# A change to a kernel

A Trainium2 kernel in Tile for eight cores. Each change is traced through the code before it is run; then its result is given, and at the end why.

## The inputs

From the reference program:

~~~python
kernel_name = 'mk_xattn_ffn_d2_seqx_r8_277810'
~~~

The reference program's inputs, by name, type and shape, before any split over the cores:

~~~text
x: bfloat16 [8, 128, 128]
ctx_768: bfloat16 [8, 77, 96]
L0_xattn_q_w: bfloat16 [128, 128]
L0_xattn_q_b: bfloat16 [128]
L0_xattn_kv_w: bfloat16 [96, 256]
L0_xattn_kv_b: bfloat16 [256]
L0_xattn_proj_w: bfloat16 [128, 128]
L0_xattn_proj_b: bfloat16 [128]
L0_ffn_norm_scale: bfloat16 [128]
L0_ffn_wg: bfloat16 [128, 16]
L0_ffn_bg: bfloat16 [16]
L0_ffn_w1: bfloat16 [16, 128, 256]
L0_ffn_b1: bfloat16 [16, 256]
L0_ffn_w2: bfloat16 [16, 128, 128]
L0_ffn_b2: bfloat16 [16, 128]
L1_xattn_Wq: bfloat16 [128, 1024]
L1_xattn_Wk: bfloat16 [96, 1024]
L1_xattn_Wv: bfloat16 [96, 1024]
L1_xattn_Wo: bfloat16 [1024, 128]
L1_xattn_bo: bfloat16 [128]
L1_ffn_Wr: bfloat16 [128, 8]
L1_ffn_br: bfloat16 [8]
L1_ffn_W1: bfloat16 [8, 128, 512]
L1_ffn_b1: bfloat16 [8, 512]
L1_ffn_W2: bfloat16 [8, 512, 128]
L1_ffn_b2: bfloat16 [8, 128]
~~~

## The kernel

This version passes the check below. Lines that stand in the diff are not repeated here, as marked.

~~~python
# ... lines 1 to 6 stand in the diff
ALU = mybir.AluOpType
AX = mybir.AxisListType
# ... lines 9 to 42 stand in the diff
        tc.psum_pool(name="ps", bufs=8) as pp,
# ... lines 44 to 114 stand in the diff
            else:
# ... lines 116 to 354 stand in the diff
        PE.transpose(xt3_ps[:], xf3[:], identf[:])
        xT3 = wp.tile([128, 128], BF, name="xT3")
        DVE.tensor_copy(xT3[:], xt3_ps[:])
# ... lines 358 to 398 stand in the diff
                    PE.matmul(t[:, e % 4, :], r[:, c, :], W2[:, e, c, :], start=False, stop=(e % 4 == 3 and c == 3))
            if hf == 0:
                ACT.copy(yb[:, 0:4, :], t[:])
            else:
                DVE.tensor_copy(yb[:, 4:6, :], t[:, 0:2, :])
                ACT.copy(yb[:, 6:8, :], t[:, 2:4, :])
            for e in range(4 * hf, 4 * hf + 4):
                PE.matmul(fin[:], D[:, e, :], yb[:, e, :], start=(e == 0), stop=(e == 7))
        mine = wp.tile([128, 128], BF, name="mine")
        DVE.scalar_tensor_tensor(mine[:], fin[:], gate[:], x3[:], op0=ALU.mult, op1=ALU.add)
        every = wp.tile([128, 8, 128], BF, name="every")
        with tc.collective(replica_groups=[list(range(8))], shared_outs=[every[:]], sems=1) as cc:
            (recv,) = cc.sems
            cc.remote_dma_broadcast_einops(every[:], mine[:], remote_sem=recv, repeat="R p f -> S p R f")
            cc.wait_inc(recv, 16, acquire=[every[:]])
        SP.dma_start(out=outs[0][:, :, :].rearrange("r p f -> p r f"), in_=every[:])
~~~

## The check

Each version is built for the chip and then run in the instruction-level simulator with its race detector on. The run must end, and the outputs must be finite and agree with the reference within bounds. A version can fail by a data race, a semaphore race, a deadlock, NaN or inf, wrong values, a read of memory that it has not written, or a refusal by the build. The simulator fills memory that was never written with NaN and refuses most reads of bytes that still belong to an earlier tile. Tile gives a tile its slot at its first write; tiles of one tag take their slots in the order in which the code first writes them, while other ready work may be reordered; a deadlock over slots is found when the kernel is built.

## Change 1, to the kernel above

~~~diff
--- before.py
+++ after.py
@@ -1,6 +1,6 @@
 import ml_dtypes
 import numpy as np
-from concourse import mybir
+from concourse import bass, mybir
 BF = mybir.dt.bfloat16
 F32 = mybir.dt.float32
 AF = mybir.ActivationFunctionType
@@ -9,34 +9,53 @@
 NH = 16
 NK = 77
 HM = NH * NK
-HMP = 1280
-NB = 10
 EPS = 1e-5
 GROUPS = [(0, 6), (6, 11), (11, 16)]
-BLKS = [(0, 4), (4, 8), (8, 10)]
+C16_HSEL = 0
+C16_ESEL = HM
+C16_ROW0 = C16_ESEL + 128
+C16_SELA = C16_ROW0 + 128
+C16_SELB = C16_SELA + 512
+C16_HEX = C16_SELB + 512
+C16_N = C16_HEX + 1024
 def input_shard_spec():
     cores = ("core_a", "core_b", "hbm")
     return {"x": (cores, None, None), "ctx_768": (cores, None, None)}
 def _consts():
     bf = ml_dtypes.bfloat16
-    f = np.arange(HMP)
-    head = np.where(f < HM, f // NK, -1)
-    hsel = (head[None, :] == np.arange(NH)[:, None]).astype(np.float32)
-    hselT = hsel.T.reshape(NB, 128, NH).transpose(1, 0, 2)
     p = np.arange(128)
-    mask = (p[:, None] // 8 == np.arange(NH)[None, :]).astype(np.float32)
-    esel = 0.5 * mask.T
-    c128 = np.concatenate([np.eye(128, dtype=np.float32), mask, hselT.reshape(128, NB * NH)], axis=1)
-    c16 = np.concatenate([hsel, esel], axis=1)
-    odd = (np.arange(4096) % 2).astype(np.float32)[None, :]
-    return c128.astype(bf), c16.astype(bf), odd.astype(bf)
+    ident = np.eye(128)
+    hma = np.zeros((128, 16))
+    hma[:77, :8] = 1
+    hma[77:, 8:] = 1
+    ol0 = np.zeros((128, 2, 128))
+    hst = np.zeros((128, 10, 16))
+    for c in range(8):
+        hst[:77, c, 2 * c] = 1
+        hst[77:, c, 2 * c + 1] = 1
+    for g in range(2):
+        for c in range(4):
+            ol0[26 * c:26 * c + 26, g, 64 * g + 16 * c + 8:64 * g + 16 * c + 16] = 1
+            hst[26 * c:26 * c + 26, 8 + g, 2 * (4 * g + c) + 1] = 1
+    c128 = np.concatenate([ident, hma, ol0.reshape(128, 256), hst.reshape(128, 160)], axis=1)
+    c16 = np.zeros((16, C16_N))
+    f = np.arange(HM)
+    c16[f // NK, C16_HSEL + f] = 1
+    c16[p // 8, C16_ESEL + p] = 1
+    c16[0, C16_ROW0:C16_ROW0 + 128] = 1
+    for k in range(4):
+        c16[k, C16_SELA + 128 * k:C16_SELA + 128 * k + 128] = 1
+        c16[k, C16_SELB + 128 * k:C16_SELB + 128 * k + 128] = 1
+    c16[4, C16_SELB:C16_SELB + 512] = 1
+    q = np.arange(1024)
+    c16[q // 64, C16_HEX + q] = 1
+    return c128.astype(bf), c16.astype(bf)
 def kernel(tc, ins, outs):
     nc = tc.nc
     PE, DVE, ACT, POOL, SP = nc.tensor, nc.vector, nc.scalar, nc.gpsimd, nc.sync
-    c128_np, c16_np, odd_np = _consts()
+    c128_np, c16_np = _consts()
     c128_d = nc.inline_tensor(c128_np, name="c128")
     c16_d = nc.inline_tensor(c16_np, name="c16")
-    odd_d = nc.inline_tensor(odd_np, name="oddrow")
     with (
         tc.sbuf_pool(name="cst", bufs=1) as cp,
         tc.sbuf_pool(name="wk", bufs=1) as wp,
@@ -44,71 +63,92 @@
     ):
         def ps(shape, dt=F32):
             return pp.tile(shape, dt, name="ps", tag="ps")
+        def ct(name, shape, dt=BF):
+            return cp.tile(shape, dt, name=name)
         def load(eng, name, shape, src, dt=BF):
-            t = cp.tile(shape, dt, name=name)
+            t = ct(name, shape, dt)
             eng.dma_start(out=t[:], in_=src)
+            return t
+        def zeros(eng, name, shape):
+            t = ct(name, shape)
+            flat = t[:]
+            if len(shape) == 3:
+                flat = flat.rearrange("p a b -> p (a b)")
+            eng.memset(flat.bitcast(F32), 0.0)
             return t
         x_sb = load(SP, "x_sb", [128, 128], ins["x"][0, :, :])
         ctx_sb = load(ACT, "ctx_sb", [NK, 96], ins["ctx_768"][0, :, :])
-        c128 = load(SP, "c128_sb", [128, 128 + 16 + NB * NH], c128_d[:, :])
-        kvw = load(ACT, "kvw", [96, 256], ins["L0_xattn_kv_w"][:, :])
+        c128 = load(SP, "c128_sb", [128, 560], c128_d[:, :])
+        kvw = ct("kvw", [97, 256])
+        ACT.dma_start(out=kvw[0:96, :], in_=ins["L0_xattn_kv_w"][:, :])
+        ACT.dma_start(out=kvw[96:97, :], in_=ins["L0_xattn_kv_b"][:].unsqueeze(0))
+        cz = zeros(DVE, "cz", [128, C16_N])
+        kX = zeros(DVE, "kX", [97, 2176])
+        cZ = zeros(DVE, "cZ", [97, 206])
+        cL = zeros(DVE, "cL", [97, 182])
+        nm0 = zeros(DVE, "nm0", [128, 128])
+        nm1 = zeros(DVE, "nm1", [128, 128])
+        Vd0 = zeros(DVE, "Vd0", [128, 1152])
+        oD0 = zeros(DVE, "oD0", [128, 1152])
+        VL0 = zeros(DVE, "VL0", [104, 384])
+        ones = ct("ones", [128, 4090])
+        POOL.memset(ones[:].bitcast(F32), 0.0)
+        POOL.memset(ones[0:8, :], 1.0)
         qw = load(SP, "qw", [128, 128], ins["L0_xattn_q_w"][:, :])
-        def row(eng, name, ap, n):
-            return load(eng, name, [1, n], ap)
-        kvb = row(ACT, "kvb", ins["L0_xattn_kv_b"][:].unsqueeze(0), 256)
-        qb = row(SP, "qb", ins["L0_xattn_q_b"][:].unsqueeze(0), 128)
-        c16 = load(SP, "c16_sb", [16, HMP + 128], c16_d[:, :])
+        qbc = load(SP, "qbc", [128, 1], ins["L0_xattn_q_b"][:].unsqueeze(1))
+        SP.dma_start(out=cz[0:16, :], in_=c16_d[:, :])
         pw = load(SP, "pw", [128, 128], ins["L0_xattn_proj_w"][:, :])
-        pb = row(SP, "pb", ins["L0_xattn_proj_b"][:].unsqueeze(0), 128)
-        nsc = row(SP, "nsc", ins["L0_ffn_norm_scale"][:].unsqueeze(0), 128)
+        pbB = load(SP, "pbB", [128, 128], ins["L0_xattn_proj_b"][:].partition_broadcast(128))
         wg = load(SP, "wg", [128, 16], ins["L0_ffn_wg"][:, :])
-        bg = row(SP, "bg", ins["L0_ffn_bg"][:].unsqueeze(0), 16)
+        nsc = load(SP, "nsc", [128, 1], ins["L0_ffn_norm_scale"][:].unsqueeze(1))
+        bgB = load(SP, "bgB", [128, 16], ins["L0_ffn_bg"][:].partition_broadcast(128))
         w1 = load(SP, "w1", [128, 16, 256], ins["L0_ffn_w1"][:, :, :].rearrange("e h i -> h e i"))
-        b1a = cp.tile([2, 4096], BF, name="b1a")
-        SP.dma_start(out=b1a[0:1, :], in_=ins["L0_ffn_b1"][:, :].flatten().unsqueeze(0))
-        SP.dma_start(out=b1a[1:2, :], in_=odd_d[:, :])
-        w2 = load(SP, "w2", [128, 16, 128], ins["L0_ffn_w2"][:, :, :].rearrange("e (q j) h -> (e q) j h", q=8))
-        b2 = load(SP, "b2", [16, 128], ins["L0_ffn_b2"][:, :])
+        b1flat = ins["L0_ffn_b1"][:, :].flatten()
+        for k in range(4):
+            SP.dma_start(out=ones[k:k + 1, :], in_=b1flat[2 * k:2 * k + 4090].unsqueeze(0))
         Wk = load(SP, "Wk", [96, 1024], ins["L1_xattn_Wk"][:, :])
         Wq = load(SP, "Wq", [128, 1024], ins["L1_xattn_Wq"][:, :])
+        w2 = load(SP, "w2", [128, 16, 128], ins["L0_ffn_w2"][:, :, :].rearrange("e (q j) h -> (e q) j h", q=8))
+        b2z = zeros(POOL, "b2z", [128, 128])
+        SP.dma_start(out=b2z[0:16, :], in_=ins["L0_ffn_b2"][:, :])
         Wv = load(SP, "Wv", [96, 1024], ins["L1_xattn_Wv"][:, :])
         Wo = load(SP, "Wo", [128, 8, 128], ins["L1_xattn_Wo"][:, :].rearrange("(c p) h -> p c h", p=128))
-        bo = row(SP, "bo", ins["L1_xattn_bo"][:].unsqueeze(0), 128)
+        boB = load(SP, "boB", [128, 128], ins["L1_xattn_bo"][:].partition_broadcast(128))
         wr = load(SP, "wr", [128, 8], ins["L1_ffn_Wr"][:, :])
-        br = row(SP, "br", ins["L1_ffn_br"][:].unsqueeze(0), 8)
+        brB = load(SP, "brB", [128, 8], ins["L1_ffn_br"][:].partition_broadcast(128))
         W1 = load(SP, "W1", [128, 8, 512], ins["L1_ffn_W1"][:, :, :].rearrange("e h f -> h e f"))
         b1e = load(SP, "b1e", [8, 512], ins["L1_ffn_b1"][:, :])
-        b1r = row(SP, "b1r", ins["L1_ffn_b1"][:, :].flatten().unsqueeze(0), 4096)
-        b2r = row(SP, "b2r", ins["L1_ffn_b2"][:, :].flatten().unsqueeze(0), 1024)
+        b2r = load(SP, "b2r", [1, 1024], ins["L1_ffn_b2"][:, :].flatten().unsqueeze(0))
         W2 = load(SP, "W2", [128, 8, 4, 128], ins["L1_ffn_W2"][:, :, :].rearrange("e (p c) h -> p e c h", c=4))
         ident = c128[:, 0:128]
-        mask = c128[:, 128:144]
-        hselT = c128[:, 144:144 + NB * NH].rearrange("p (b h) -> p b h", b=NB)
-        hsel = c16[:, 0:HMP]
-        esel = c16[:, HMP:HMP + 128]
-        ones = cp.tile([2, 128], BF, name="ones")
-        POOL.memset(ones[:], 1.0)
-        mhalf = cp.tile([128, 1], F32, name="mhalf")
+        hma = c128[:, 128:144]
+        oL0 = c128[:, 144:400].rearrange("p (g n) -> p g n", g=2)
+        hst = c128[:, 400:560].rearrange("p (b h) -> p b h", b=10)
+        hsel = cz[:, C16_HSEL:C16_HSEL + HM]
+        esel = cz[:, C16_ESEL:C16_ESEL + 128]
+        row0 = cz[:, C16_ROW0:C16_ROW0 + 128]
+        sels = (cz[:, C16_SELA:C16_SELA + 512], cz[:, C16_SELB:C16_SELB + 512])
+        hexp = cz[:, C16_HEX:C16_HEX + 1024]
+        ACT.preload_act_table(AF.Ln)
+        epsc = ct("epsc", [128, 1], F32)
+        DVE.memset(epsc[:], EPS)
+        mhalf = ct("mhalf", [128, 1], F32)
         POOL.memset(mhalf[:], -0.5)
-        onesf = cp.tile([1, 128], F32, name="onesf")
-        POOL.memset(onesf[:], 1.0)
-        Kx0 = cp.tile([128, HMP], BF, name="Kx0")
-        Vx0 = cp.tile([128, HMP], BF, name="Vx0")
-        POOL.memset(Kx0[:, HM:], 0.0)
-        POOL.memset(Vx0[:, HM:], 0.0)
-        identf = cp.tile([128, 128], F32, name="identf")
+        identf = ct("identf", [128, 128], F32)
         POOL.tensor_copy(identf[:], ident)
-        Kx1 = cp.tile([128, 8, 2, NK], BF, name="Kx1")
-        POOL.memset(Kx1[:], 0.0)
-        Vx1 = cp.tile([128, 8, 410], BF, name="Vx1")
-        POOL.memset(Vx1[:], 0.0)
-        A1 = cp.tile([128, HMP], BF, name="A1")
-        POOL.memset(A1[:, HM:], 0.0)
-        def layernorm(src, out, name, rms=False):
+        ge = zeros(POOL, "ge", [128, 128])
+        Kx1 = zeros(POOL, "Kx1", [128, 8 * 154])
+        VL1 = zeros(POOL, "VL1", [104, 8, 128])
+        b2p = zeros(POOL, "b2p", [128, 1024])
+        rec = zeros(POOL, "rec", [128, 128])
+        A1 = ct("A1", [128, HM])
+        def stats(src, name):
             st = wp.tile([128, 6], F32, name=name + "_st")
             DVE.bn_stats(st[:], src)
             mv = wp.tile([128, 2], F32, name=name + "_mv")
             DVE.bn_aggr(mv[:], st[:])
+            return mv
+        def rstd_pow(mv, name, rms=False):
             ve = wp.tile([128, 1], F32, name=name + "_ve")
             if rms:
                 DVE.tensor_scalar(ve[:], mv[:, 1:2], 1.0 + EPS, EPS * EPS, op0=ALU.mult, op1=ALU.add)
@@ -116,239 +156,280 @@
                 DVE.tensor_scalar(ve[:], mv[:, 1:2], EPS, None, op0=ALU.add)
             sc = wp.tile([128, 1], F32, name=name + "_rs")
             POOL.tensor_tensor(sc[:], ve[:], mhalf[:], op=ALU.pow)
+            return sc
+        def layernorm(src, out, name, rms=False):
+            mv = stats(src, name)
+            sc = rstd_pow(mv, name, rms)
             DVE.tensor_scalar(out, src, mv[:, 0:1], sc[:], op0=ALU.subtract, op1=ALU.mult)
+            return mv
+        DVE.tensor_copy(
+            kX[:].rearrange("p (h x) -> p h x", x=136)[:, :, 0:8],
+            kvw[:, 0:128].rearrange("p (h d) -> p h d", d=8),
+        )
         ct_ps = ps([96, NK], BF)
         PE.transpose(ct_ps[:], ctx_sb[:], ident[0:NK, 0:NK])
-        ctxT = cp.tile([96, NK], BF, name="ctxT")
-        ACT.copy(ctxT[:], ct_ps[:])
+        DVE.memset(cZ[96:97, 77:154], 1.0)
+        DVE.memset(cL[96:97, 78:104], 1.0)
+        ACT.copy(cZ[0:96, 77:154], ct_ps[:])
+        DVE.tensor_copy(cL[0:96, 78:104], ct_ps[:, 51:77])
+        ctxT1 = cZ[:, 77:154]
+        winA = cZ[:, 77:205]
+        winB = cZ[:, 0:128]
+        K0 = ct("K0", [128, HM])
+        for i, (h0, h1) in enumerate(GROUPS):
+            t = ps([128, h1 - h0, NK])
+            for h in range(h0, h1):
+                PE.matmul(t[:, h - h0, :], kX[:, 128 * h:128 * h + 128], ctxT1, start=(h == h0), stop=(h == h1 - 1))
+            dst, src = K0[:, h0 * NK:h1 * NK], t[:].rearrange("p h m -> p (h m)")
+            if i == 1:
+                DVE.tensor_copy(dst, src)
+            else:
+                ACT.copy(dst, src)
         xn = wp.tile([128, 128], BF, name="xn0")
         layernorm(x_sb[:], xn[:], "ln0")
-        def expand0(col, dst, eng):
-            t = ps([128, NK])
-            PE.matmul(t[:], kvw[:, col:col + 128], ctxT[:], start=True, stop=False)
-            PE.matmul(t[:], kvb[:, col:col + 128], ones[0:1, 0:NK], start=False, stop=True)
-            ts = wp.tile([128, NK], BF, name=f"kv{col}")
-            ACT.copy(ts[:], t[:])
-            eng.tensor_tensor(
-                dst[:, 0:HM].rearrange("p (h m) -> p h m", h=NH),
-                ts[:].unsqueeze(1).to_broadcast([128, NH, NK]),
-                mask.unsqueeze(2).to_broadcast([128, NH, NK]),
-                op=ALU.mult,
-            )
-        expand0(0, Kx0, DVE)
-        expand0(128, Vx0, POOL)
         xt_ps = ps([128, 128], BF)
         PE.transpose(xt_ps[:], xn[:], ident)
         xnT0 = wp.tile([128, 128], BF, name="xnT0")
         DVE.tensor_copy(xnT0[:], xt_ps[:])
         q_ps = ps([128, 128])
-        PE.matmul(q_ps[:], qw[:], xnT0[:], start=True, stop=False)
-        PE.matmul(q_ps[:], qb[:], ones[0:1, :], start=False, stop=True)
+        PE.matmul(q_ps[:], qw[:], xnT0[:], start=True, stop=True)
         qT = wp.tile([128, 128], BF, name="qT")
-        ACT.mul(qT[:], q_ps[:], 8 ** -0.5)
-        def attention_probs(lhs, K, name):
-            nm = wp.tile([128, NH], BF, name=name + "_nm")
+        DVE.tensor_scalar(qT[:], q_ps[:], qbc[:], 8 ** -0.5, op0=ALU.add, op1=ALU.mult)
+        def own(t, c):
+            return t[:, 154 * c:154 * c + 128]
+        def left(t, g):
+            return t.rearrange("p (c m) -> p c m", m=154)[:, 4 * g:4 * g + 4, 128:154]
+        def attention_probs(lhs, K, nm, name):
             for (h0, h1) in GROUPS:
-                n = (h1 - h0) * NK
                 s = ps([128, h1 - h0, NK])
                 PE.matmul(s[:].rearrange("p h m -> p (h m)"), lhs, K[:, h0 * NK:h1 * NK], start=True, stop=True)
                 DVE.tensor_reduce(nm[:, h0:h1], s[:], axis=AX.X, op=ALU.max, negate=True)
-            nt = ps([NH, 128], BF)
+            sL = ps([104, 2, 128])
+            for g in range(2):
+                PE.matmul(sL[:, g, :], left(K, g), lhs, start=(g == 0), stop=False)
+            so = []
+            for k in range(2):
+                s = ps([128, 4, 128])
+                for c in range(4):
+                    PE.matmul(s[:, c, :], own(K, 4 * k + c), lhs, start=(c == 0), stop=False)
+                so.append(s)
+            nt = ps([128, 128], BF)
             PE.transpose(nt[:], nm[:], ident)
-            nmT = wp.tile([NH, 128], BF, name=name + "_nmT")
+            nmT = wp.tile([128, 128], BF, name=name + "_nmT")
             DVE.tensor_copy(nmT[:], nt[:])
-            PT = wp.tile([128, NB, 128], BF, name=name + "_PT")
-            for (b0, b1) in BLKS:
-                s = ps([128, b1 - b0, 128])
-                for b in range(b0, b1):
-                    PE.matmul(s[:, b - b0, :], K[:, b * 128:(b + 1) * 128], lhs, start=(b == b0), stop=False)
-                for b in range(b0, b1):
-                    PE.matmul(s[:, b - b0, :], hsel[:, b * 128:(b + 1) * 128], nmT[:], start=False, stop=(b == b1 - 1))
-                ACT.activation(PT[:, b0:b1, :], s[:], AF.Exp)
-            return PT
-        PT0 = attention_probs(qT[:], Kx0, "a0")
-        Vb = cp.tile([128, NB, 144], BF, name="Vb")
-        POOL.tensor_copy(Vb[:, :, 128:144], hselT)
-        for (b0, b1) in ((0, 5), (5, 10)):
-            t = ps([128, b1 - b0, 128], BF)
-            for b in range(b0, b1):
-                PE.transpose(t[:, b - b0, :], Vx0[:, b * 128:(b + 1) * 128], ident)
-            ACT.copy(Vb[:, b0:b1, 0:128], t[:])
-        u = ps([128, 144])
-        for b in range(NB):
-            PE.matmul(u[:], PT0[:, b, :], Vb[:, b, :], start=(b == 0), stop=(b == NB - 1))
-        rc = wp.tile([128, NH], F32, name="rc0")
-        DVE.reciprocal(rc[:], u[:, 128:144])
-        o = wp.tile([128, 128], BF, name="o0")
-        DVE.tensor_tensor(
-            o[:].rearrange("p (h d) -> p h d", h=NH),
-            u[:, 0:128].rearrange("p (h d) -> p h d", h=NH),
-            rc[:].unsqueeze(2).to_broadcast([128, NH, 8]),
-            op=ALU.mult,
+            PTL = wp.tile([104, 2, 128], BF, name=name + "_PTL")
+            PT = wp.tile([128, 8, 128], BF, name=name + "_PT")
+            for g in range(2):
+                PE.matmul(sL[:, g, :], left(hsel, g), nmT[:], start=False, stop=(g == 1))
+            ACT.activation(PTL[:], sL[:], AF.Exp)
+            for k in range(2):
+                for c in range(4):
+                    PE.matmul(so[k][:, c, :], own(hsel, 4 * k + c), nmT[:], start=False, stop=(c == 3))
+                ACT.activation(PT[:, 4 * k:4 * k + 4, :], so[k][:], AF.Exp)
+            return PT, PTL
+        PT0, PTL0 = attention_probs(qT[:], K0[:], nm0, "a0")
+        DVE.tensor_copy(
+            oD0[:].rearrange("p (c x) -> p c x", x=144)[:, :, 0:16], hma.unsqueeze(1).to_broadcast([128, 8, 16])
         )
-        ot_ps = ps([128, 128], BF)
-        PE.transpose(ot_ps[:], o[:], ident)
-        oT = wp.tile([128, 128], BF, name="oT0")
-        DVE.tensor_copy(oT[:], ot_ps[:])
+        vv = kvw[:, 128:256].rearrange("p (c two d) -> p two c d", two=2, d=8)
+        vd_ps = ps([128, 2, 64])
+        PE.matmul(vd_ps[:, 0, :], winA, vv[:, 0], start=True, stop=False)
+        PE.matmul(vd_ps[:, 1, :], winB, vv[:, 1], start=False, stop=True)
+        Vd0v = Vd0[:].rearrange("p (c x) -> p c x", x=144)
+        for two in range(2):
+            ACT.copy(Vd0v[:, :, 8 * two:8 * two + 8], vd_ps[:, two, :].rearrange("p (c d) -> p c d", d=8))
+        vl_ps = ps([104, 2, 4, 8])
+        vlv = kvw[:, 128:256].rearrange("p (g c x) -> p g c x", g=2, c=4)
+        for c in range(4):
+            PE.matmul(vl_ps[:, :, c, :], cL[:, 78 - 26 * c:182 - 26 * c], vlv[:, :, c, 8:16], start=(c == 0), stop=(c == 3))
+        VL0v = VL0[:].rearrange("p (g x) -> p g x", x=192)[:, :, 0:64].rearrange("p g (c y) -> p g c y", y=16)[:, :, :, 8:16]
+        for g in range(2):
+            ACT.copy(VL0v[:, g], vl_ps[:, g])
+        xpb = wp.tile([128, 128], F32, name="xpb")
+        POOL.tensor_add(xpb[:], x_sb[:], pbB[:])
+        s_ps = ps([128, 128])
+        u_ps = ps([128, 128])
+        for g in range(2):
+            PE.matmul(s_ps[:], oL0[0:104, g, :], PTL0[:, g, :], start=(g == 0), stop=False)
+        for g in range(2):
+            PE.matmul(u_ps[:], VL0[:, 128 * g:128 * g + 128], PTL0[:, g, :], start=(g == 0), stop=False)
+        for c in range(8):
+            PE.matmul(s_ps[:], oD0[:, 128 * c:128 * c + 128], PT0[:, c, :], start=False, stop=(c == 7))
+        for c in range(8):
+            PE.matmul(u_ps[:], Vd0[:, 128 * c:128 * c + 128], PT0[:, c, :], start=False, stop=(c == 7))
+        lns = wp.tile([128, 128], F32, name="lns0")
+        ACT.activation(lns[:], s_ps[:], AF.Ln)
+        rs0 = wp.tile([128, 128], F32, name="rs0")
+        ACT.activation(rs0[:], lns[:], AF.Exp, scale=-1.0)
+        ACT.preload_act_table(AF.Sigmoid)
+        oT0 = wp.tile([128, 128], BF, name="oT0")
+        DVE.tensor_tensor(oT0[:], u_ps[:], rs0[:], op=ALU.mult)
         pr = ps([128, 128])
-        PE.matmul(pr[:], oT[:], pw[:], start=True, stop=False)
-        PE.matmul(pr[:], ones[0:1, :], pb[:], start=False, stop=True)
+        PE.matmul(pr[:], oT0[:], pw[:], start=True, stop=True)
         x1 = wp.tile([128, 128], F32, name="x1")
-        DVE.tensor_add(x1[:], pr[:], x_sb[:])
-        nsT_ps = ps([128, 1])
-        PE.matmul(nsT_ps[:], nsc[:], ones[0:1, 0:1], start=True, stop=True)
-        nsT = cp.tile([128, 1], F32, name="nsT")
-        ACT.copy(nsT[:], nsT_ps[:])
-        wgf = cp.tile([128, 16], F32, name="wgf")
+        DVE.tensor_add(x1[:], pr[:], xpb[:])
+        wgf = ct("wgf", [128, 16], F32)
         POOL.tensor_copy(wgf[:], wg[:])
-        bgf = cp.tile([1, 16], F32, name="bgf")
-        POOL.tensor_copy(bgf[:], bg[:])
+        nsf = ct("nsf", [128, 1], F32)
+        POOL.tensor_copy(nsf[:], nsc[:])
         xf = wp.tile([128, 128], F32, name="xf1")
-        layernorm(x1[:], xf[:], "ln1", rms=True)
+        mv1 = layernorm(x1[:], xf[:], "ln1", rms=True)
         xt1_ps = ps([128, 128])
         PE.transpose(xt1_ps[:], xf[:], identf[:])
         xT1 = wp.tile([128, 128], BF, name="xT1")
-        DVE.tensor_scalar(xT1[:], xt1_ps[:], nsT[:], None, op0=ALU.mult)
+        DVE.tensor_scalar(xT1[:], xt1_ps[:], nsf[:], None, op0=ALU.mult)
         xT1f = wp.tile([128, 128], F32, name="xT1f")
-        ACT.mul(xT1f[:], xt1_ps[:], nsT[:])
+        ACT.mul(xT1f[:], xt1_ps[:], nsf[:])
+        rsl = rstd_pow(mv1, "ln1b")
+        x1l = wp.tile([128, 128], F32, name="x1l")
+        POOL.tensor_scalar(x1l[:], x1[:], mv1[:, 0:1], rsl[:], op0=ALU.subtract, op1=ALU.mult)
+        POOL.tensor_add(x1l[:], x1l[:], x1[:])
+        w1v = w1[:].rearrange("h e (i j ab) -> h j ab (e i)", i=8, j=16)
+        def moe0_mm(g):
+            pab = []
+            for ab in range(2):
+                t = ps([128, 4, 128])
+                for k in range(4):
+                    PE.matmul(t[:, k, :], w1v[:, 4 * g + k, ab, :], xT1[:], start=(k == 0), stop=False)
+                o = 8 * g + ab
+                PE.matmul(t[:].rearrange("p k t -> p (k t)"), ones[:, o:o + 32 * 127 + 1:32], sels[ab], start=False, stop=True)
+                pab.append(t)
+            return pab
         lg_ps = ps([128, 16])
-        PE.matmul(lg_ps[:], xT1f[:], wgf[:], start=True, stop=False)
-        PE.matmul(lg_ps[:], onesf[:], bgf[:], start=False, stop=True)
+        PE.matmul(lg_ps[:], xT1f[:], wgf[:], start=True, stop=True)
         lg = wp.tile([128, 16], F32, name="lg0")
-        DVE.tensor_copy(lg[:], lg_ps[:])
+        DVE.tensor_add(lg[:], lg_ps[:], bgB[:])
         m8 = wp.tile([128, 8], F32, name="m8")
         DVE.max(m8[:], lg[:])
         nmx = wp.tile([128, 1], F32, name="nmx0")
         DVE.tensor_scalar(nmx[:], m8[:, 0:1], -1.0, None, op0=ALU.mult)
-        ex = wp.tile([128, 16], F32, name="ex0")
-        ACT.activation(ex[:], lg[:], AF.Exp, bias=nmx[:])
-        ge = wp.tile([128, 16], BF, name="ge0")
-        DVE.scalar_tensor_tensor(ge[:], lg[:], m8[:, 3:4], ex[:], op0=ALU.is_ge, op1=ALU.mult)
+        s1 = wp.tile([128, 16], F32, name="s1")
+        ACT.activation(s1[:], lg[:], AF.Sigmoid, bias=nmx[:])
+        s2 = wp.tile([128, 16], F32, name="s2")
+        ACT.activation(s2[:], lg[:], AF.Sigmoid, bias=m8[:, 0:1], scale=-1.0)
+        s3 = wp.tile([128, 16], F32, name="s3")
+        DVE.reciprocal(s3[:], s2[:])
+        s4 = wp.tile([128, 16], F32, name="s4")
+        DVE.tensor_mul(s4[:], s1[:], s3[:])
+        grs = wp.tile([128, 1], F32, name="grs0")
         gs = wp.tile([128, 1], F32, name="gs0")
-        DVE.reduce_sum(gs[:], ge[:], axis=AX.X)
-        grs = wp.tile([128, 1], F32, name="grs0")
+        DVE.scalar_tensor_tensor(ge[:, 0:16], lg[:], m8[:, 3:4], s4[:], op0=ALU.is_ge, op1=ALU.mult)
+        DVE.reduce_sum(gs[:], ge[:, 0:16], axis=AX.X)
         DVE.reciprocal(grs[:], gs[:])
-        gt_ps = ps([16, 128], BF)
+        gt_ps = ps([128, 128], BF)
         PE.transpose(gt_ps[:], ge[:], ident)
-        geT = wp.tile([16, 128], BF, name="geT")
+        geT = wp.tile([128, 128], BF, name="geT")
         DVE.tensor_copy(geT[:], gt_ps[:])
         G_ps = ps([128, 128])
         PE.matmul(G_ps[:], esel, geT[:], start=True, stop=True)
         G = wp.tile([128, 128], BF, name="G")
-        DVE.tensor_copy(G[:], G_ps[:])
-        w1v = w1[:].rearrange("h e (i j ab) -> h j ab (e i)", i=8, j=16)
-        b1v = b1a[:].rearrange("o (p j ab) -> o j ab p", j=16, ab=2)
+        ACT.copy(G[:], G_ps[:])
         y0 = ps([128, 128])
-        PE.matmul(y0[:], geT[:], b2[:], start=True, stop=False)
+        PE.matmul(y0[:], geT[:], b2z[:], start=True, stop=False)
+        Gb = G[:].unsqueeze(1).to_broadcast([128, 4, 128])
         for g in range(4):
-            pab = []
-            for ab in range(2):
-                t = ps([128, 4, 128])
-                for k in range(4):
-                    j = 4 * g + k
-                    PE.matmul(t[:, k, :], w1v[:, j, ab, :], xT1[:], start=(k == 0), stop=False)
-                    PE.matmul(t[:, k, :], b1v[:, j, ab, :], ones[:], start=False, stop=(k == 3))
-                pab.append(t)
-            a = wp.tile([128, 4, 128], BF, name=f"a_{g}")
+            pab = moe0_mm(g)
+            sh = [128, 4, 128]
+            def tl(n, dt=BF):
+                return wp.tile(sh, dt, name=f"{n}_{g}")
+            a, sg, u, b, b_, p, pG = tl("a"), tl("sg"), tl("u"), tl("b"), tl("bc"), tl("p"), tl("pG")
             DVE.tensor_scalar(a[:], pab[0][:], 7.0, None, op0=ALU.min)
-            th = wp.tile([128, 4, 128], BF, name=f"th_{g}")
-            ACT.activation(th[:], a[:], AF.Tanh, scale=0.851)
-            b = wp.tile([128, 4, 128], BF, name=f"b_{g}")
-            DVE.tensor_scalar(b[:], pab[1][:], 8.0, -6.0, op0=ALU.min, op1=ALU.max)
-            pr2 = wp.tile([128, 4, 128], BF, name=f"pq_{g}")
-            DVE.tensor_tensor(pr2[:], a[:], b[:], op=ALU.mult)
-            pg = wp.tile([128, 4, 128], BF, name=f"pg_{g}")
-            DVE.tensor_tensor(pg[:], pr2[:], G[:].unsqueeze(1).to_broadcast([128, 4, 128]), op=ALU.mult)
-            qg = wp.tile([128, 4, 128], BF, name=f"qg_{g}")
-            DVE.tensor_tensor(qg[:], th[:], pg[:], op=ALU.mult)
+            ACT.activation(sg[:], a[:], AF.Sigmoid, scale=1.702)
+            ACT.copy(b_[:], pab[1][:])
+            DVE.tensor_scalar(b[:], b_[:], 8.0, -6.0, op0=ALU.min, op1=ALU.max)
+            (POOL if g < 3 else DVE).tensor_tensor(p[:], b[:], Gb, op=ALU.mult)
+            DVE.tensor_tensor(u[:], a[:], sg[:], op=ALU.mult)
+            DVE.tensor_tensor(pG[:], u[:], p[:], op=ALU.mult)
             for k in range(4):
                 j = 4 * g + k
-                PE.matmul(y0[:], pg[:, k, :], w2[:, j, :], start=False, stop=False)
-            for k in range(4):
-                j = 4 * g + k
-                PE.matmul(y0[:], qg[:, k, :], w2[:, j, :], start=False, stop=(j == 15))
+                PE.matmul(y0[:], pG[:, k, :], w2[:, j, :], start=False, stop=(j == 15))
+        ACT.preload_act_table(AF.Ln)
         x2 = wp.tile([128, 128], F32, name="x2")
-        x1l = wp.tile([128, 128], F32, name="x1l")
-        layernorm(x1[:], x1l[:], "ln1b")
-        POOL.tensor_add(x1l[:], x1l[:], x1[:])
         DVE.scalar_tensor_tensor(x2[:], y0[:], grs[:], x1l[:], op0=ALU.mult, op1=ALU.add)
         wt_ps = ps([128, 8, 128], BF)
         for c in range(8):
             PE.transpose(wt_ps[:, c, :], Wq[:, c * 128:(c + 1) * 128], ident)
-        WqT = cp.tile([128, 8, 128], BF, name="WqT")
+        WqT = ct("WqT", [128, 8, 128])
         ACT.copy(WqT[:], wt_ps[:])
+        Kx1v = Kx1[:].rearrange("p (c a m) -> p c a m", c=8, a=2)
         for (c0, c1) in ((0, 6), (6, 8)):
             t = ps([128, c1 - c0, NK])
             for c in range(c0, c1):
-                PE.matmul(t[:, c - c0, :], Wk[:, c * 128:(c + 1) * 128], ctxT[:], start=(c == c0), stop=(c == c1 - 1))
-            ACT.mul(Kx1[0:64, c0:c1, 0, :], t[0:64, :, :], 0.125)
-            ACT.mul(Kx1[64:128, c0:c1, 1, :], t[64:128, :, :], 0.125)
+                PE.matmul(t[:, c - c0, :], Wk[:, c * 128:(c + 1) * 128], cZ[0:96, 77:154], start=(c == c0), stop=(c == c1 - 1))
+            ACT.mul(Kx1v[0:64, c0:c1, 0, :], t[0:64, :, :], 0.125)
+            ACT.mul(Kx1v[64:128, c0:c1, 1, :], t[64:128, :, :], 0.125)
         for (c0, c1) in ((0, 3), (3, 6), (6, 8)):
             t = ps([128, c1 - c0, 154])
             for c in range(c0, c1):
-                PE.matmul(t[:, c - c0, :], WqT[:, c, :], Kx1[:, c, :, :].rearrange("p a m -> p (a m)"), start=(c == c0), stop=(c == c1 - 1))
+                PE.matmul(t[:, c - c0, :], WqT[:, c, :], Kx1[:, 154 * c:154 * c + 154], start=(c == c0), stop=(c == c1 - 1))
             ACT.copy(A1[:, c0 * 154:c1 * 154], t[:].rearrange("p c m -> p (c m)"))
-        for (c0, c1) in ((0, 6), (6, 8)):
-            t = ps([128, c1 - c0, NK])
-            for c in range(c0, c1):
-                PE.matmul(t[:, c - c0, :], Wv[:, c * 128:(c + 1) * 128], ctxT[:], start=(c == c0), stop=(c == c1 - 1))
-            ACT.copy(Vx1[0:64, c0:c1, 128:128 + NK], t[0:64, :, :])
-            ACT.copy(Vx1[64:128, c0:c1, 128 + NK:282], t[64:128, :, :])
-        VW = cp.tile([128, NB, 128], BF, name="VW")
-        for (b0, b1) in BLKS:
-            t = ps([128, b1 - b0, 128])
-            prs = [(b, c) for b in range(b0, b1) for c in range(8) if 154 * c < 128 * b + 128 and 154 * c + 154 > 128 * b]
-            for i, (b, c) in enumerate(prs):
-                off = 128 + 128 * b - 154 * c
-                PE.matmul(t[:, b - b0, :], Vx1[:, c, off:off + 128], Wo[:, c, :], start=(i == 0), stop=(i == len(prs) - 1))
-            ACT.copy(VW[:, b0:b1, :], t[:])
+        V1 = ct("V1", [128, 8, 128])
+        Wvv = Wv[:].rearrange("p (c a d) -> p a c d", a=2, d=64)
+        for k in range(2):
+            t = ps([128, 2, 4, 64])
+            for a, win in enumerate((winA, winB)):
+                PE.matmul(t[:, a].rearrange("p c d -> p (c d)"), win[0:96, :], Wvv[:, a, 4 * k:4 * k + 4, :], start=(a == 0), stop=(a == 1))
+            ACT.copy(V1[:, 4 * k:4 * k + 4, :].rearrange("p c (a d) -> p a c d", a=2), t[:])
+        t = ps([104, 2, 4, 64])
+        for c in range(4):
+            PE.matmul(t[:, :, c, :], cL[0:96, 78 - 26 * c:182 - 26 * c], Wvv[:, 1, c:8:4, :], start=(c == 0), stop=(c == 3))
+        ACT.copy(VL1[:, :, 64:128], t[:].rearrange("p g c d -> p (g c) d"))
         xn2 = wp.tile([128, 128], BF, name="xn2")
         layernorm(x2[:], xn2[:], "ln2")
+        x2b = wp.tile([128, 128], F32, name="x2b")
+        POOL.tensor_add(x2b[:], x2[:], boB[:])
         xt2_ps = ps([128, 128], BF)
         PE.transpose(xt2_ps[:], xn2[:], ident)
         xT2 = wp.tile([128, 128], BF, name="xT2")
         DVE.tensor_copy(xT2[:], xt2_ps[:])
-        PT1 = attention_probs(xT2[:], A1, "a1")
+        PT1, PTL1 = attention_probs(xT2[:], A1[:], nm1, "a1")
         sm = ps([NH, 128])
-        for b in range(NB):
-            PE.matmul(sm[:], hselT[:, b, :], PT1[:, b, :], start=(b == 0), stop=(b == NB - 1))
-        rec = wp.tile([NH, 128], BF, name="rec1")
-        with nc.allow_low_precision(reason="softmax normalizer"):
-            DVE.reciprocal(rec[:], sm[:])
+        for g in range(2):
+            PE.matmul(sm[:], hst[0:104, 8 + g, :], PTL1[:, g, :], start=(g == 0), stop=False)
+        for c in range(8):
+            PE.matmul(sm[:], hst[:, c, :], PT1[:, c, :], start=False, stop=(c == 7))
+        lns1 = wp.tile([NH, 128], F32, name="lns1")
+        ACT.activation(lns1[:], sm[:], AF.Ln)
+        ACT.activation(rec[0:NH, :], lns1[:], AF.Exp, scale=-1.0)
         ao = ps([128, 128])
-        PE.matmul(ao[:], ones[0:1, :], bo[:], start=True, stop=False)
-        PN = wp.tile([128, NB, 128], BF, name="PN")
-        for (b0, b1) in BLKS:
-            t = ps([128, b1 - b0, 128])
-            for b in range(b0, b1):
-                PE.matmul(t[:, b - b0, :], hsel[:, b * 128:(b + 1) * 128], rec[:], start=(b == b0), stop=(b == b1 - 1))
-            DVE.tensor_tensor(PN[:, b0:b1, :], t[:], PT1[:, b0:b1, :], op=ALU.mult)
-            for b in range(b0, b1):
-                PE.matmul(ao[:], PN[:, b, :], VW[:, b, :], start=False, stop=(b == NB - 1))
+        for k in range(2):
+            u = ps([128, 4, 128])
+            for c in range(4):
+                PE.matmul(u[:, c, :], V1[:, 4 * k + c, :], PT1[:, 4 * k + c, :], start=(c == 0), stop=False)
+                PE.matmul(u[:, c, :], VL1[:, 4 * k + c, :], PTL1[:, k, :], start=False, stop=(c == 3))
+            us = wp.tile([128, 4, 128], BF, name=f"us{k}")
+            (ACT.copy if k == 0 else DVE.tensor_copy)(us[:], u[:])
+            r = ps([128, 4, 128])
+            for c in range(4):
+                cc = 4 * k + c
+                PE.matmul(r[:, c, :], hexp[:, cc * 128:cc * 128 + 128], rec[:], start=(c == 0), stop=(c == 3))
+            oT = wp.tile([128, 4, 128], BF, name=f"oT1_{k}")
+            DVE.tensor_tensor(oT[:], r[:], us[:], op=ALU.mult)
+            for c in range(4):
+                PE.matmul(ao[:], oT[:, c, :], Wo[:, 4 * k + c, :], start=(k == 0 and c == 0), stop=(k == 1 and c == 3))
         x3 = wp.tile([128, 128], F32, name="x3")
-        DVE.tensor_add(x3[:], ao[:], x2[:])
-        wrf = cp.tile([128, 8], F32, name="wrf")
+        DVE.tensor_add(x3[:], ao[:], x2b[:])
+        wrf = ct("wrf", [128, 8], F32)
         POOL.tensor_copy(wrf[:], wr[:])
-        brf = cp.tile([1, 8], F32, name="brf")
-        POOL.tensor_copy(brf[:], br[:])
         bt_ps = ps([128, 4, 8], BF)
         b1ev = b1e[:].rearrange("e (p c) -> e c p", c=4)
         for c in range(4):
             PE.transpose(bt_ps[:, c, :], b1ev[:, c, :], ident[0:8, 0:8])
-        b1p = cp.tile([128, 8, 4], BF, name="b1p")
+        b1p = ct("b1p", [128, 8, 4])
         DVE.tensor_copy(b1p[:].rearrange("p e c -> p c e"), bt_ps[:])
-        nb1 = cp.tile([128, 8, 4], BF, name="nb1")
+        b1f = ct("b1f", [128, 8, 4], F32)
+        POOL.tensor_copy(b1f[:], b1p[:])
+        nb1 = ct("nb1", [128, 8, 4])
         POOL.tensor_scalar(nb1[:], b1p[:], -1.0, 0.0, op0=ALU.mult, op1=ALU.add)
-        b2p = cp.tile([1, 8, 128], BF, name="b2p")
-        DVE_E = (0, 2, 4, 6)
+        ACT_E = (1, 4, 6)
         for hf in range(2):
             t = ps([1, 4, 128])
-            PE.matmul(t[:].rearrange("o e h -> o (e h)"), ones[0:1, 0:1], b2r[:, hf * 512:(hf + 1) * 512], start=True, stop=False)
-            es = [e for e in range(4 * hf, 4 * hf + 4) if e in DVE_E]
+            es = [e for e in range(4 * hf, 4 * hf + 4) if e not in ACT_E]
+            PE.matmul(t[:].rearrange("o e h -> o (e h)"), ident[0:1, 0:1], b2r[:, hf * 512:(hf + 1) * 512], start=True, stop=False)
             for e in es:
                 for c in range(4):
                     PE.matmul(t[:, e % 4, :], b1p[:, e, c:c + 1], W2[:, e, c, :], start=False, stop=(e == es[-1] and c == 3))
-            ACT.copy(b2p[:, 4 * hf:4 * hf + 4, :], t[:])
+            ACT.copy(b2p[0:1, hf * 512:(hf + 1) * 512], t[:].rearrange("o e h -> o (e h)"))
         xf3 = wp.tile([128, 128], F32, name="xf3")
         layernorm(x3[:], xf3[:], "ln3")
         xt3_ps = ps([128, 128])
@@ -358,41 +439,35 @@
         xT3f = wp.tile([128, 128], F32, name="xT3f")
         ACT.copy(xT3f[:], xt3_ps[:])
         lr_ps = ps([128, 8])
-        PE.matmul(lr_ps[:], xT3f[:], wrf[:], start=True, stop=False)
-        PE.matmul(lr_ps[:], onesf[:], brf[:], start=False, stop=True)
+        PE.matmul(lr_ps[:], xT3f[:], wrf[:], start=True, stop=True)
         lr = wp.tile([128, 8], F32, name="lr")
-        DVE.tensor_copy(lr[:], lr_ps[:])
+        DVE.tensor_add(lr[:], lr_ps[:], brB[:])
         nmx1 = wp.tile([128, 1], F32, name="nmx1")
         DVE.tensor_reduce(nmx1[:], lr[:], axis=AX.X, op=ALU.max, negate=True)
-        ex1 = wp.tile([128, 8], F32, name="ex1")
-        ACT.activation(ex1[:], lr[:], AF.Exp, bias=nmx1[:])
         oh = wp.tile([128, 8], F32, name="oh")
         DVE.tensor_scalar(oh[:], lr[:], nmx1[:], 0.0, op0=ALU.add, op1=ALU.is_ge)
+        ex1 = wp.tile([128, 8], F32, name="ex1")
         gsum = wp.tile([128, 1], F32, name="gsum1")
-        DVE.reduce_sum(gsum[:], ex1[:], axis=AX.X)
+        ACT.activation(ex1[:], lr[:], AF.Exp, bias=nmx1[:], accum_out=gsum[:])
         gate = wp.tile([128, 1], F32, name="gate1")
         DVE.reciprocal(gate[:], gsum[:])
         D = wp.tile([128, 8, 128], BF, name="D")
         for e in range(8):
             POOL.tensor_scalar(D[:, e, :], ident, oh[:, e:e + 1], 0.0, op0=ALU.mult, op1=ALU.add)
         W1v = W1[:].rearrange("h e (p c) -> h e c p", c=4)
-        b1rv = b1r[:].rearrange("o (e p c) -> o e c p", e=8, c=4)
-        ya = []
         yb = wp.tile([128, 8, 128], BF, name="yb")
         fin = ps([128, 128])
         for hf in range(2):
             t = ps([128, 4, 128])
-            PE.matmul(t[:].rearrange("p e h -> p (e h)"), ones[0:1, :], b2p[:, 4 * hf:4 * hf + 4, :].rearrange("o e h -> o (e h)"), start=True, stop=False)
+            PE.matmul(t[:].rearrange("p e h -> p (e h)"), row0, b2p[:, hf * 512:(hf + 1) * 512], start=True, stop=False)
             for e in range(4 * hf, 4 * hf + 4):
                 h = ps([128, 4, 128])
-                last = e not in DVE_E
                 for c in range(4):
-                    PE.matmul(h[:, c, :], W1v[:, e, c, :], xT3[:], start=(c == 0), stop=(c == 3 and not last))
-                    if last:
-                        PE.matmul(h[:, c, :], b1rv[:, e, c, :], ones[0:1, :], start=False, stop=(c == 3))
+                    PE.matmul(h[:, c, :], W1v[:, e, c, :], xT3[:], start=(c == 0), stop=(c == 3))
                 r = wp.tile([128, 4, 128], BF, name=f"r_{e}")
-                if last:
-                    ACT.activation(r[:], h[:], AF.Relu)
+                if e in ACT_E:
+                    for c in range(4):
+                        ACT.activation(r[:, c, :], h[:, c, :], AF.Relu, bias=b1f[:, e, c:c + 1])
                 else:
                     DVE.tensor_tensor(r[:], h[:], nb1[:, e, :].unsqueeze(2).to_broadcast([128, 4, 128]), op=ALU.max)
                 for c in range(4):
~~~

### Trace

1. The diff, in order:
- Imports: `bass` is added.
- `_consts`: `c128` is now 560 columns and `c16` is 16 x `C16_N`; `odd` is gone.
- Loads: zero-padded tiles `cz`, `kX`, `cZ`, `cL`, `nm0/1`, `Vd0`, `oD0`, `VL0`, `b2z`, `ge`, `Kx1`, `VL1`, `b2p`, `rec`; a `ones` tile carrying shifted b1 rows; broadcast biases.
- Helpers: layernorm is split into `stats` and `rstd_pow`.
- Layer 0: K by sliding windows, attention over 8 "own" blocks plus "left" blocks, normalizer by Ln/Exp.
- MoE 0: sigmoid gate and activation, b1 by one selector matmul.
- Layer 1: V per head, `rec`, `hexp`, bias through `x2b`.
- Last FFN: `ACT_E`, per-partition ReLU bias, `b2p` padded to 128 rows, `accum_out`.
- PSUM stays on tag `ps`, 8 slots.

2. Constant widths. 128+16+256+160 = 560, matching `[128, 560]`. `C16_N` = 1232+128+128+512+512+1024 = 3536, even, so `bitcast(F32)` divides. The other widths (2176, 206, 182, 128, 1152, 384, 4090, 1232, 1024) are even too.

3. Are the padded tiles fully written before full-height reads? `cz` is zeroed over 128 rows, then `cz[0:16, :]` is loaded. `kvw` gets rows 0–95 and 96 by two DMAs. `cZ` gets zeros, row 96 columns 77:154 set to 1.0, and rows 0–95 from `ct_ps`; `cL` likewise at 78:104. `nm0` and `nm1` are zeroed and then written in columns 0–15. `rec`, `ge`, `b2p` and `b2z` follow the same pattern. Tile orders these overlapping writes. No NaN reaches a padded contraction.

4. K0 windows. Head h sits at columns 136h to 136h+7; the window is 128h to 128h+127, so its offset is 8h. For h=0 it is 0; h=7 gives 952 in [896,1024), offset 56; h=15 gives 2040 in [1920,2048), offset 120. Neighbour h-1 ends at 136h-129, below 128h for h up to 15; neighbour h+1 starts at 136h+136, past the end. Row 96 carries the bias. Six heads take 462 fp32, within a bank.

5. Is the split of 154 columns consistent? `own` for c=7 is 1078:1206, inside 1232. It holds 77 columns of head 2c and 51 of head 2c+1; `left` takes 128:154, giving 4 x 26 = 104 rows per g. `sL` is 256 fp32. The g=0 matmul clears the bank's bits; g=1 overwrites fresh columns; the `hsel` matmuls then accumulate. The Trainium skill's PSUM page states that a matmul without `first_mm` overwrites where the bit is clear and adds where it is set, so a single start per bank suffices for `sL`, `so`, `vd_ps` and `u`. That closes it.

6. V and denominators in layer 0. `winA` = 77:205 puts ctx in rows 0–76 and zeros after; `winB` = 0:128 puts ctx 0–50 in rows 77–127. `cL[:, 78-26c:182-26c]` puts ctx 51–76 at rows 26c: c=0 is 78:182, c=3 is 0:104. `Vd0` and `oD0` use pitch 144 against windows of 128, offset 16c; block c-1 ends at 144c-129, below 128c for c up to 7. `VL0` for g=1 starts at 192 in window 128:256, offset 64. `oL0` uses 64g+16c+8, the odd head. Every output partition of `s_ps` belongs to one head, so its sum includes the term near exp(0). Could Ln see zero? The max term stays near 1, so no.

7. b1 by selector. Row k of `ones` holds `b1flat[2k:2k+4090]`; k=3 ends at 4096. The strided slice starts at o=8g+ab and reads o+32p; the largest, 25+4064 = 4089, is within 4090. The value is b1 at 32p + 2(4g+k) + ab, which is (e,i),j,ab. `SELB` row 4 adds the 1 that `odd` gave; row 4 of `ones` is 1.0 since the DMAs cover only rows 0–3. Rows 5–7 hold 1.0, but the selector is zero there. Correct on all trips.

8. Activation algebra. Before: 0.5·G·a·b·(1+tanh(0.851a)). Now `esel` is 1 and a·sigmoid(1.702a)·b·G is equal. The gate ratio sigmoid(z)/sigmoid(-z) is exp(z) with z = lg - max; the `s2` arguments are nonnegative, so the reciprocal is bounded by 2.

9. Layer 1. `V1` takes 2x4x64 = 512 fp32, one bank. `Wvv[:, 1, c:8:4, :]` gives chunks c and c+4, matching `t[:, :, c, :]`. `VL1[:, 4k+c]` is nonzero only in rows 26c.. and columns 64:128, the odd head. `hexp` chunk cc selects heads 2cc and 2cc+1. `r` (PSUM) times `us` (SBUF) has one PSUM input. `bo` returns through `x2b`.

10. Last FFN. `ACT_E` = (1,4,6) applies relu(h+b1). The others use max(h,-b1), and their b1·W2 goes into `b2p` for es = 0,2,3 and then 5,7. `row0` is a single row of ones, so it broadcasts `b2p` row 0. `b1f` is fp32 and written by POOL first.

11. PSUM slots. Attention holds at most `sL`, two `so` and `nt` together after three short score tiles. Layer 0 then has `vd_ps`, `vl_ps`, `s_ps`, `u_ps`. MoE holds `y0` and pairs of `pab`; the second attention's output holds `ao`, `u`, `r`; the end holds `fin`, `t`, `h`. Eight slots cover the tiles in code order, with no cycle visible.

12. Legality. `qbc` is a bf16 pointer scalar; the Trainium skill's VectorE scalar-operand text allows a [P,1] operand of its own dtype. POOL instructions read only SBUF. The `ct_ps[:, 51:77]` read starts at byte 102; the skill's PSUM page permits element-aligned bf16 reads. The removed low-precision block guarded a DVE reciprocal that no longer exists; ACT writes `rec`. `preload_act_table` and multi-dimensional matmul operands remain the less certain builder points; the Trainium skill does not say how the builder names them. SBUF use stays below the limit.

13. No step leaves a fault. The riskiest new access is the strided `ones` slice, closed by 25+4064 = 4089 below 4090 together with `POOL.memset(ones[:].bitcast(F32), 0.0)`. The forecast is a pass, with residual doubt about builder checks and rounding.

Verdict before the run: it passes the check (chance of passing: 80 in 100).

### Result

The version was refused by the build.

~~~text
AssertionError: matmul: the stationary operand (lhsT) lowers to [[1232, 128], [154, 4], [1, 26]], which must be a [K, M] pattern with exactly one free dimension (got 3 dims including the partition dim); slice or rearrange lhsT so its free dims merge (the compiler back end: "RHS AP can only have one free dimension")
~~~

## Trying a fix

The build rejects a stationary operand with two free dims, `[154, 4]` and `[1, 26]`; only one is allowed. The row length 1232 is `HM`, the width of `K0`, so the operand is `left(K, g)` in the first `attention_probs`. Change 1 added `left`, which takes columns 128:154 of four 154-column chunks: 26 adjacent elements, then a jump to 154, which cannot merge. `left(hsel, g)` has the same shape, with row length 3536, and `A1` repeats it in layer 1. The repair can supply 104 adjacent columns per g. Packing all eight pieces into a 208-column tile does so and keeps the row order 26c that `cL`, `oL0` and `hst` expect. Splitting into matmuls would instead start outputs at partition 26. The other printed stationary operands have one free dim or merge, as `w1v` does (256 = 8 x 32).

~~~diff
--- before.py
+++ after.py
@@ -198,7 +198,14 @@
         def own(t, c):
             return t[:, 154 * c:154 * c + 128]
-        def left(t, g):
-            return t.rearrange("p (c m) -> p c m", m=154)[:, 4 * g:4 * g + 4, 128:154]
+        def pack_left(eng, t, name):
+            d = ct(name, [128, 208])
+            eng.tensor_copy(
+                d[:].rearrange("p (c m) -> p c m", m=26),
+                t.rearrange("p (c m) -> p c m", m=154)[:, :, 128:154],
+            )
+            return d
+        hselL = pack_left(POOL, hsel, "hselL")
         def attention_probs(lhs, K, nm, name):
+            KL = pack_left(DVE, K, name + "_KL")
             for (h0, h1) in GROUPS:
                 s = ps([128, h1 - h0, NK])
@@ -207,5 +214,5 @@
             sL = ps([104, 2, 128])
             for g in range(2):
-                PE.matmul(sL[:, g, :], left(K, g), lhs, start=(g == 0), stop=False)
+                PE.matmul(sL[:, g, :], KL[:, 104 * g:104 * g + 104], lhs, start=(g == 0), stop=False)
             so = []
             for k in range(2):
@@ -221,5 +228,5 @@
             PT = wp.tile([128, 8, 128], BF, name=name + "_PT")
             for g in range(2):
-                PE.matmul(sL[:, g, :], left(hsel, g), nmT[:], start=False, stop=(g == 1))
+                PE.matmul(sL[:, g, :], hselL[:, 104 * g:104 * g + 104], nmT[:], start=False, stop=(g == 1))
             ACT.activation(PTL[:], sL[:], AF.Exp)
             for k in range(2):
~~~

Each stationary operand is now 104 adjacent columns of a fully written tile, and the values are unchanged bf16 copies. Three tiles add 1248 bytes per partition, and the PSUM tiles stay as they were. The main remaining risk is a later builder check that the first refusal hid, such as `vv[:, 0]` with two free dims against the flat `vd_ps[:, 0, :]`, or a numerical bound. The repair itself weighs little against that. Chance of passing: 76 in 100.

The patched version passed the check.

The run confirms that the packed operands build and that the patched version stays within the bounds; it was not run on a chip. The patch cures the fault for the check and keeps the block layout. It gives up direct slicing: the `sL` matmuls now wait for copies into `KL` and `hselL`. The two replaced operands were not tested apart. The feared refusal of `vv[:, 0]` against `vd_ps[:, 0, :]` did not come.

## Why change 1 failed

The deciding rule is the build's own: a stationary operand is a `[K, M]` pattern with one free dimension. Two free dimensions merge only where the outer step equals the inner step times the inner count, and a gap between the pieces prevents that. Before the change, the key and `hsel` operands were whole blocks `b * 128:(b + 1) * 128`, each a single run of adjacent columns.

On a chip. The build refuses this version, so no program exists and nothing reaches a chip.

On a chip. The build refuses this version, so no program exists and nothing reaches a chip.

The trace in hindsight. Step 5 went wrong. It checked `left` only for its count, "giving 4 x 26 = 104 rows per g", and for accumulation flags, never for the access pattern that `[:, 4 * g:4 * g + 4, 128:154]` lowers to. Setting the outer step beside the inner run would have shown the gap.

Step 12 set aside "multi-dimensional matmul operands" as less certain and opened none. Sorting them by position would have singled out `left` as stationary; by contrast `vv[:, 0]`, `vlv` and `Wvv` stand in the moving position, and the patched version passed with them unchanged.

Step 13's "No step leaves a fault" is therefore false too. The slice of `ones` that it calls the riskiest new access has a single free dimension, step 32 and count 128, so it meets the rule that `left` breaks.

To carry over. When a change feeds a matmul's stationary operand from a strided slice of a rearranged view, write out its step and count pairs and check that the free dimensions merge into one: outer step equal to inner step times inner count.
